# A change to a kernel

A Trainium2 kernel in Tile. Each change is traced through the code before it is run; then its result is given, and at the end why.

## The inputs

The reference program's inputs, by name, type and shape:

~~~text
L0_attn_x: float32 [1, 1024, 512]
L0_attn_Wq: float32 [4096, 512]
L0_attn_Wk: float32 [1024, 512]
L0_attn_Wv: float32 [1024, 512]
L0_attn_Wo: float32 [512, 4096]
L0_attn_q_norm_w: float32 [128]
L0_attn_k_norm_w: float32 [128]
L0_ffn_gate_w: int32 [512, 1792]
L0_ffn_gate_z: int32 [4, 1792]
L0_ffn_gate_s: float32 [4, 1792]
L0_ffn_up_w: int32 [512, 1792]
L0_ffn_up_z: int32 [4, 1792]
L0_ffn_up_s: float32 [4, 1792]
L0_ffn_down_w: int32 [1792, 512]
L0_ffn_down_z: int32 [14, 512]
L0_ffn_down_s: float32 [14, 512]
~~~

## The kernel

This version passes the check below.

~~~python
import math
from contextlib import ExitStack
import numpy as np
import concourse.bass as bass
import concourse.tile as tile
from concourse import mybir
from concourse.masks import make_identity
from concourse._compat import with_exitstack
F32 = mybir.dt.float32
F32R = mybir.dt.float32r
F16 = mybir.dt.float16
BF16 = mybir.dt.bfloat16
I32 = mybir.dt.int32
AF = mybir.ActivationFunctionType
ALU = mybir.AluOpType
AX = mybir.AxisListType
PSUM = bass.MemoryType.PSUM
DRAM = bass.MemoryType.DRAM
P = 128
S = 1024
DM = 512
H = 32
HKV = 8
NH = 4
HD = 128
FF = 1792
NI = FF // P
NT = S // P
HT = NT // 2
KT = DM // P
WARM = 40
QB = 256
NQT = QB // P
MAGIC = 0x5F3759DF
Q_SCALE = 2.0**11
P_SCALE = 2.0**14
V_SCALE = 2.0**14
FIRST_ORDER = (3, 2, 1, 0)
ORDER = (2, 3, 0, 1)
LAST_ORDER = (2, 3, 1, 0)
AV_LAG = 9
FINISH_BLOCK = 3
KEYS_BLOCK = 2
VALUES_BLOCK = 3
WO_SPLIT = 6
WO_LOAD = 10
GATE_LOADS = [25, 26, 28, 30]
GATE_SUMS = [27, 28, 30, 31]
GATE_STEP = 2
PF_BUFS = 5
P16_BUFS = 4
_START = 2 ** (-(2 ** (-(math.log2(H) - 3))))
SLOPES = np.array([_START * _START**i for i in range(H)], dtype=np.float32)
@with_exitstack
def attention_gated_by_ffn_kernel(ctx, tc, x, gu_w, gu_z, gu_s, dn_w, dn_z, dn_s, wq, wkv, wo, qnw, knw, out):
    nc = tc.nc
    ve, se, ge, te, sp = nc.vector, nc.scalar, nc.gpsimd, nc.tensor, nc.sync
    const = ctx.enter_context(tc.tile_pool(name="const", bufs=1))
    dram = ctx.enter_context(tc.tile_pool(name="scratch", bufs=1, space=DRAM))
    psum = ctx.enter_context(tc.tile_pool(name="psum", bufs=2, space=PSUM))
    def ps2(name):
        return psum.tile([P, 2, 512], F32, tag="s", name=name)
    def ps1(tag, name):
        return psum.tile([P, 512], F32, tag=tag, name=name)
    def rsqrt_seed(v, y):
        ve.tensor_scalar(y.bitcast(I32), v.bitcast(I32), 1, None, ALU.logical_shift_right)
        ve.tensor_scalar(y.bitcast(I32), y.bitcast(I32), -1, MAGIC, ALU.mult, ALU.add)
    def rsqrt(pool, v, y, name, meanwhile):
        t = pool.tile([P, v.shape[1]], F32, name=f"{name}_t")
        se.activation(y, v, AF.Sqrt)
        meanwhile()
        ve.reciprocal(y, y)
        ve.scalar_tensor_tensor(t, v, -0.5, y, ALU.mult, ALU.mult)
        ve.tensor_tensor(t, t, y, ALU.mult)
        ve.scalar_tensor_tensor(y, t, 1.5, y, ALU.add, ALU.mult)
    def split_r(src, hi, lo, meanwhile=lambda: None):
        se.copy(hi, src)
        meanwhile()
        ve.tensor_tensor(lo, src, hi.bitcast(F32), ALU.subtract)
    def mm3(ps, lhs, rhs, first, last):
        (lh, ll), (rh, rl) = lhs, rhs
        te.matmul(ps, lhsT=lh, rhs=rh, start=first, stop=False)
        te.matmul(ps, lhsT=lh, rhs=rl, start=False, stop=False)
        te.matmul(ps, lhsT=ll, rhs=rh, start=False, stop=last)
    ident = const.tile([P, P], F32, name="ident")
    make_identity(nc, ident)
    ones_bf = const.tile([P, P], BF16, name="ones_bf")
    ve.memset(ones_bf, 1.0)
    rv = const.tile([P, HKV], F32, name="rv")
    wn = const.tile([P, HD], F32, name="wn")
    cs = const.tile([P, 1], F32, name="cs")
    rc = const.tile([P, 1], F32, name="rc")
    kd = [dram.tile([NT, P, 2 * HD], F16, name=f"kd{g}") for g in range(HKV)]
    vd = [dram.tile([P, NT, 2 * HD], F16, name=f"vd{g}") for g in range(HKV)]
    qd = [dram.tile([NT, P, 2 * NH * HD], F16, name=f"qd{g}") for g in range(HKV)]
    ald = [dram.tile([1, 2 * HD], F32, name=f"ald{i}") for i in range(HKV // 2)]
    gd = dram.tile([NT, P, DM], F32, name="gd")
    left = ExitStack()
    xp = left.enter_context(tc.tile_pool(name="xnT", bufs=1))
    xth = xp.tile([P, KT, S], F32R, name="xth")
    xtl = xp.tile([P, KT, S], F32R, name="xtl")
    wp = left.enter_context(tc.tile_pool(name="w", bufs=1))
    wide = ctx.enter_context(tc.tile_pool(name="wide", bufs=2, side="right"))
    ffn = ExitStack()
    fp = ffn.enter_context(tc.tile_pool(name="ffn", bufs=1, side="right"))
    h = fp.tile([P, NI, S], F32, name="h")
    gp = ffn.enter_context(tc.tile_pool(name="gu", bufs=2, side="right"))
    gu_raw, gu_hl = {}, {}
    def gu_load(it):
        wi = gp.tile([P, KT, 256], I32, tag="wi", name=f"gui{it}")
        if it:
            sp.dma_start(wi, gu_w[it])
        else:
            sp.dma_start(wi[:, :, :P], gu_w[it][:, :, :P])
        zi = gp.tile([P, 256], I32, tag="zi", name=f"guz{it}")
        si = gp.tile([P, 256], F32, tag="si", name=f"gus{it}")
        sp.dma_start(zi, gu_z[:, it].unsqueeze(1).to_broadcast([KT, P // KT, 256]))
        sp.dma_start(si, gu_s[:, it].unsqueeze(1).to_broadcast([KT, P // KT, 256]))
        if not it:
            sp.dma_start(wi[:, :, P:], gu_w[it][:, :, P:])
        gu_raw[it] = (wi, zi, si)
    def gate_or_up(half):
        return slice(0, 256) if half is None else slice(half * P, half * P + P)
    def gu_subtract(it, half=None):
        if len(gu_raw[it]) == 3:
            gu_raw[it] += (gp.tile([P, KT, 256], F32, tag="wf", name=f"guf{it}"),)
        wi, zi, si, wf = gu_raw[it]
        c = gate_or_up(half)
        ve.tensor_tensor(wf[:, :, c], wi[:, :, c], zi[:, c].unsqueeze(1).to_broadcast(list(wf[:, :, c].shape)), ALU.subtract)
    def gu_scale(it, half=None):
        wi, zi, si, wf = gu_raw[it]
        c = gate_or_up(half)
        ge.tensor_tensor(wf[:, :, c], wf[:, :, c], si[:, c].unsqueeze(1).to_broadcast(list(wf[:, :, c].shape)), ALU.mult)
    def gu_dequant(it):
        gu_subtract(it)
        gu_scale(it)
    def gu_split(it, half=None, meanwhile=lambda: None):
        if it not in gu_hl:
            wh = gp.tile([P, KT, 256], F32R, tag="wh", name=f"guh{it}")
            wl = gp.tile([P, KT, 256], F32R, tag="wl", name=f"gul{it}")
            gu_hl[it] = (wh, wl)
        c = gate_or_up(half)
        wh, wl = gu_hl[it]
        split_r(gu_raw[it][3][:, :, c], wh[:, :, c], wl[:, :, c], meanwhile)
    def gu_products(it, tb, step=512):
        wh, wl = gu_hl[it]
        ps = ps2(f"gu_ps{it}_{tb}")
        for m in range(2):
            ws = slice(m * P, m * P + P)
            for c0 in range(0, 512, step):
                cols = slice(tb * 512 + c0, tb * 512 + c0 + step)
                early = step < 512 and tb + c0 == 0
                passes = ((wh, xth), (wh, xtl), (wl, xth)) if early else ((wh, xth), (wl, xth), (wh, xtl))
                for k, (w, xt) in enumerate(passes):
                    for j in range(KT):
                        te.matmul(
                            ps[:, m, c0 : c0 + step],
                            lhsT=w[:, j, ws],
                            rhs=xt[:, j, cols],
                            start=k + j == 0,
                            stop=k == 2 and j == KT - 1,
                        )
        return ps
    def gu_act(it, tb, ps):
        sg = gp.tile([P, 512], F32, tag="sg", name=f"sg{it}_{tb}")
        se.activation(sg, ps[:, 0, :], AF.Silu)
        ve.tensor_tensor(h[:, it, tb * 512 : tb * 512 + 512], sg, ps[:, 1, :], ALU.mult)
    mv = [const.tile([P, HT, 2], F32, name=f"mv{i}") for i in range(2)]
    rstd, xs, xn, xt_ps, st = {}, {}, {}, {}, {}
    def ln_load(t):
        if t < HT:
            xs[t] = gp.tile([P, DM], F32, tag="dsi" if t % 2 else "dzi", name=f"xs{t}")
        else:
            k = t - HT
            xs[t] = h[:, NI - 2 + k // 2, (k % 2) * DM : (k % 2 + 1) * DM]
        sp.dma_start(xs[t], x[t * P : (t + 1) * P, :])
    def ln_stats(t):
        st[t] = const.tile([P, 6], F32, tag="st", name=f"st{t}", bufs=3)
        ve.bn_stats(st[t], xs[t])
    def ln_moments(t):
        ve.bn_aggr(mv[t // HT][:, t % HT, :], st.pop(t))
    def ln_rstd(half, meanwhile=lambda: None):
        var = const.tile([P, HT], F32, name=f"var{half}")
        ve.tensor_scalar(var, mv[half][:, :, 1], 1e-5, None, ALU.add)
        rstd[half] = const.tile([P, HT], F32, name=f"rstd{half}")
        rsqrt(const, var, rstd[half], f"ln{half}", meanwhile)
    def ln_norm(t):
        half, r = divmod(t, HT)
        xn[t] = gp.tile([P, DM], F32, tag="hl" if t % 2 else "hh", name=f"xn{t}", bufs=3)
        ve.tensor_scalar(xn[t], xs[t], mv[half][:, r, 0:1], rstd[half][:, r : r + 1], ALU.subtract, ALU.mult)
    def ln_transpose(t):
        xt_ps[t] = ps1("o" if t % 2 else "m", f"xt_ps{t}").rearrange("p (j c) -> p j c", j=KT)
        src = xn[t].rearrange("p (c j) -> p j c", j=KT)
        for j in range(KT):
            te.transpose(xt_ps[t][:, j, :], src[:, j, :], ident)
    def ln_split(t):
        cols = slice(t * P, (t + 1) * P)
        split_r(xt_ps[t], xth[:, :, cols], xtl[:, :, cols])
    for t in range(HT):
        ln_load(t)
    gu_load(0)
    gu_load(1)
    for t in range(HT, NT):
        ln_load(t)
    warm = ps1("m", "warm")
    for i in range(WARM):
        te.transpose(warm[:, :P], ident, ident)
    for t in range(HT):
        ln_stats(t)
        if t:
            ln_moments(t - 1)
    ln_moments(HT - 1)
    ln_rstd(0, lambda: gu_subtract(0, 0))
    gu_scale(0, 0)
    for t in range(HT):
        ln_norm(t)
        ln_transpose(t)
    gu_subtract(0, 1)
    gu_scale(0, 1)
    gu_split(0, 0, lambda: (ln_split(0), ln_split(1)))
    ln_split(2)
    ln_split(3)
    gu_subtract(1, 0)
    gu_scale(1, 0)
    gu_split(0, 1)
    ps = gu_products(0, 0, 256)
    gu_subtract(1, 1)
    gu_scale(1, 1)
    gu_split(1, 0)
    for t in range(HT, NT):
        ln_stats(t)
        if t > HT:
            ln_moments(t - 1)
        if t == HT + 1:
            gu_split(1, 1)
    ln_moments(NT - 1)
    ln_rstd(1)
    for t in range(HT, NT):
        ln_norm(t)
    gu_act(0, 0, ps)
    ps = gu_products(1, 0)
    for t in range(HT, NT):
        ln_transpose(t)
        ln_split(t)
    gu_act(1, 0, ps)
    gu_load(2)
    gu_dequant(2)
    gu_act(0, 1, gu_products(0, 1, 256))
    gu_split(2)
    gu_act(1, 1, gu_products(1, 1))
    dn_raw, dn_w_hl, dn_h_hl = {}, {}, {}
    def dn_load(it):
        if it % 2 == 0:
            wi = gp.tile([P, 2, DM], I32, tag="wi", name=f"dni{it}")
            sp.dma_start(wi, dn_w[it * P : (it + 2) * P, :].rearrange("(t p) c -> p t c", p=P))
            wf = gp.tile([P, 2, DM], F32, tag="wf", name=f"dnf{it}")
            wh = gp.tile([P, 2, DM], F32R, tag="wh", name=f"dnh{it}")
            wl = gp.tile([P, 2, DM], F32R, tag="wl", name=f"dnl{it}")
            dn_raw["pair"] = (wi, wf, wh, wl)
        zi = gp.tile([P, DM], I32, tag="dzi", name=f"dnz{it}")
        si = gp.tile([P, DM], F32, tag="dsi", name=f"dns{it}")
        sp.dma_start(zi, dn_z[it].partition_broadcast(P))
        sp.dma_start(si, dn_s[it].partition_broadcast(P))
        dn_raw[it] = tuple(w[:, it % 2, :] for w in dn_raw["pair"]) + (zi, si)
    def dn_dequant(it):
        wi, wf, wh, wl, zi, si = dn_raw[it]
        ve.tensor_tensor(wf, wi, zi, ALU.subtract)
        ge.tensor_tensor(wf, wf, si, ALU.mult)
    def dn_split_w(it):
        wi, wf, wh, wl, zi, si = dn_raw.pop(it)
        split_r(wf, wh, wl)
        dn_w_hl[it] = (wh, wl)
    def dn_split_h(it, tb):
        hh = gp.tile([P, 512], F32R, tag="hh", name=f"hh{it}_{tb}", bufs=3)
        hl = gp.tile([P, 512], F32R, tag="hl", name=f"hl{it}_{tb}", bufs=3)
        split_r(h[:, it, tb * 512 : tb * 512 + 512], hh, hl)
        dn_h_hl[it, tb] = (hh, hl)
    qwb = wp.tile([P, HD], F32, name="qwb")
    kwb = wp.tile([P, HD], F32, name="kwb")
    wm = wp.tile([P, 1], F32, name="wm")
    def norm_weights():
        sp.dma_start(qwb, qnw.partition_broadcast(P))
        sp.dma_start(kwb, knw.partition_broadcast(P))
        ve.tensor_tensor(wn, qwb, kwb, ALU.mult)
        ve.tensor_reduce(wm, wn, AX.X, ALU.max, apply_absolute_value=True)
        ve.tensor_scalar(wm, wm, 1e-5, None, ALU.max)
        ve.tensor_scalar(cs, wm, 1.0 / (Q_SCALE * Q_SCALE * math.sqrt(HD)), None, ALU.mult)
        ve.reciprocal(rc, cs)
        ve.reciprocal(wm, wm)
        ve.tensor_scalar(wn, wn, wm, -Q_SCALE, ALU.mult, ALU.mult)
    clock, finishing = [0], {}
    def finish_step():
        for f in finishing.pop(clock[0], ()):
            f()
        clock[0] += 1
    def defer(steps, f):
        finishing.setdefault(clock[0] + steps, []).append(f)
    def spare(k, name):
        return ps2(name)[:, 0, :] if k else ps1("m", name)
    class Projection:
        def __init__(self, k, kind, i):
            self.k, self.kind, self.i, self.name = k, kind, i, f"{kind}{i}"
            self.n = NH if kind == "q" else 2
            self.f, self.ss, self.inv = {}, {}, {}
        def load(self, j):
            if j == 0:
                self.raw = wide.tile([P, KT, 512], F32, tag="wide", name=f"w{self.name}")
            sp.dma_start(self.raw[:, j], (wq if self.kind == "q" else wkv)[self.i, :, j])
        def squares(self):
            if self.kind == "kv":
                self.sq = wp.tile([P, KT, 256], BF16, tag="sq", name=f"sq{self.i}")
                se.activation(self.sq, self.raw[:, :, 256:512], AF.Square)
        def norms(self):
            if self.kind == "kv":
                pn = spare(self.k, f"n2_ps{self.i}")[:, :256]
                for j in range(KT):
                    te.matmul(pn, lhsT=ones_bf, rhs=self.sq[:, j, :], start=j == 0, stop=j == KT - 1)
                self.al = wp.tile([P, 256], F32, tag="al", name=f"al{self.i}")
                ve.tensor_scalar(self.al, pn, DM / V_SCALE**2, 1e-30, ALU.mult, ALU.max)
                rsqrt_seed(self.al, self.al)
        def scale(self):
            if self.kind == "kv":
                sp.dma_start(ald[self.i], self.al[0:1, :])
                wv = self.raw[:, :, 256:512]
                ve.tensor_tensor(wv, wv, self.al.unsqueeze(1).to_broadcast([P, KT, 256]), ALU.mult)
        def factors(self):
            if self.kind == "kv":
                self.ri = wp.tile([P, 2], F32, tag="ri", name=f"ri{self.i}")
                sp.dma_start(self.ri, ald[self.i].rearrange("o (i p) -> p (o i)", p=P))
        def undo(self):
            if self.kind == "kv":
                ve.reciprocal(self.ri, self.ri)
                ve.tensor_scalar(rv[:, 2 * self.i : 2 * self.i + 2], self.ri, 1.0 / P_SCALE, None, ALU.mult)
        def split(self, j):
            if j == 0:
                self.wh = wp.tile([P, KT, 512], F32R, tag="wh", name=f"wh_{self.name}", bufs=2)
                self.wl = wp.tile([P, KT, 512], F32R, tag="wl", name=f"wl_{self.name}", bufs=2)
            se.copy(self.wh[:, j], self.raw[:, j])
            ve.tensor_tensor(self.wl[:, j], self.raw[:, j], self.wh[:, j].bitcast(F32), ALU.subtract)
        def tile(self, t):
            n, half, r = self.n, t // HT, t % HT
            if r == 0:
                self.f[half] = fq.tile([P, HT, n, HD], F32, tag="f", name=f"f_{self.name}_{half}", bufs=3)
                self.ss[half] = fq.tile([P, HT, n], F32, tag="ss", name=f"ss_{self.name}_{half}", bufs=3)
                self.jk = wp.tile([P, NH, HD], BF16, tag="jk", name=f"jk_{self.name}_{half}")
            ps = ps1("o" if t % 2 else "m", f"ps_{self.name}_{t}")
            rows = slice(t * P, (t + 1) * P)
            for j in range(KT):
                mm3(ps, (xth[:, j, rows], xtl[:, j, rows]), (self.wh[:, j, :], self.wl[:, j, :]), j == 0, j == KT - 1)
            se.copy(self.f[half][:, r], ps[:, : n * HD].rearrange("p (g d) -> p g d", g=n))
            for i in range(n):
                se.activation(self.jk[:, i], ps[:, i * HD : (i + 1) * HD], AF.Square, accum_out=self.ss[half][:, r, i : i + 1])
            if self.kind == "kv":
                v16 = wp.tile([P, 2, 2, HD], F16, tag="v16", name=f"v16_{self.i}_{t}", bufs=3)
                vp = ps[:, 256:512].rearrange("p (g d) -> p g d", g=2)
                se.copy(v16[:, :, 0, :], vp)
                ve.tensor_tensor(v16[:, :, 1, :], vp, v16[:, :, 0, :], ALU.subtract)
                defer(1, lambda: self.store_values(t, v16))
        def store_values(self, t, v16):
            for i in range(2):
                sp.dma_start(vd[2 * self.i + i][:, t, :], v16[:, i].rearrange("p a d -> p (a d)"))
        def inverse(self, half):
            m = HT * self.n
            a = fq.tile([P, m], F32, tag="ms", name=f"ms_{self.name}_{half}")
            y = fq.tile([P, m], F32, tag="inv", name=f"inv_{self.name}_{half}")
            w = fq.tile([P, m], F32, tag="nwt", name=f"nwt_{self.name}_{half}")
            ve.tensor_scalar(a, self.ss[half].rearrange("p t g -> p (t g)"), 1.0 / HD, 1e-6, ALU.mult, ALU.add)
            rsqrt_seed(a, y)
            self.inv[half] = (y, a, w)
        def newton(self, half, last):
            y, a, w = self.inv[half]
            c = Q_SCALE if last and self.kind == "q" else 1.0
            ge.tensor_tensor(w, a, y, ALU.mult)
            ge.tensor_tensor(w, w, y, ALU.mult)
            ge.tensor_scalar(w, w, -0.5 * c, 1.5 * c, ALU.mult, ALU.add)
            ge.tensor_tensor(y, y, w, ALU.mult)
        def normalize(self, t):
            half, r, n = t // HT, t % HT, self.n
            f = self.f[half][:, r]
            ib = self.inv[half][0][:, n * r : n * r + n].unsqueeze(2).to_broadcast([P, n, HD])
            ge.tensor_tensor(f, f, ib, ALU.mult)
        def halves(self, t):
            f = self.f[t // HT][:, t % HT]
            n = self.n
            if self.kind == "q":
                a16 = fq.tile([P, 2, n, HD], F16, tag="a16", name=f"q16_{self.i}_{t}", bufs=5)
                hi, lo = a16[:, 0], a16[:, 1]
            else:
                a16 = fq.tile([P, 2, 2, HD], F16, tag="a16", name=f"k16_{self.i}_{t}", bufs=5)
                hi, lo = a16[:, :, 0, :], a16[:, :, 1, :]
                ve.tensor_tensor(f, f, wn.unsqueeze(1).to_broadcast([P, 2, HD]), ALU.mult)
            ve.tensor_copy(hi, f)
            ve.tensor_tensor(lo, f, hi, ALU.subtract)
            defer(2 if self.k == len(projections) - 1 else 1, lambda: self.transposed(t, a16))
        def transposed(self, t, a16):
            tr = fq.tile([P, 2 * self.n, P], F16, tag="tr", name=f"tr_{self.name}_{t}", bufs=5)
            sp.dma_start_transpose(tr, a16.rearrange("p a g d -> p (a g d)"))
            defer(4 if self.k == len(projections) - 1 else 2, lambda: self.store(t, tr))
        def store(self, t, tr):
            if self.kind == "q":
                sp.dma_start(qd[self.i][t], tr.rearrange("p c t -> p (c t)"))
            else:
                for i in range(2):
                    sp.dma_start(kd[2 * self.i + i][t], tr[:, 2 * i : 2 * i + 2].rearrange("p c t -> p (c t)"))
    projections = []
    for pr in range(HKV // 2):
        for kind, i in (("kv", pr), ("q", 2 * pr), ("q", 2 * pr + 1)):
            projections.append(Projection(len(projections), kind, i))
    def prepare(k, t):
        if k < len(projections):
            p = projections[k]
            if t == 0:
                p.squares()
            elif t == 1:
                p.norms()
            elif t == 3:
                p.scale()
            elif t == 5:
                p.factors()
            elif t == 7:
                p.undo()
            if p.kind == "q" and 2 <= t < 6:
                p.split(t - 2)
            elif p.kind == "kv" and 4 <= t < 6:
                p.split(2 * t - 8)
                p.split(2 * t - 7)
    for it in range(2, NI):
        if it < 2 + 2 * KT:
            projections[(it - 2) // KT].load((it - 2) % KT)
        elif it == 2 + 2 * KT:
            norm_weights()
        if NI - 5 <= it < NI - 1:
            prepare(0, it - NI + 5)
        if it + 1 < NI:
            gu_load(it + 1)
            gu_dequant(it + 1)
        else:
            dn_load(0)
            dn_load(1)
            dn_dequant(0)
        gu_act(it, 0, gu_products(it, 0))
        if it + 1 < NI:
            gu_split(it + 1)
        else:
            dn_split_w(0)
            dn_split_h(0, 0)
        gu_act(it, 1, gu_products(it, 1))
    acc = {}
    for it in range(NI):
        for tb in range(2):
            if it == 0 and tb == 0:
                acc[0] = [ps1("o" if i % 2 else "m", f"dn_ps0_{i}") for i in range(4)]
            elif it == 0:
                pair = [ps2(f"dn_ps1_{i}") for i in range(2)]
                acc[1] = [pair[i // 2][:, i % 2, :] for i in range(4)]
            if tb == 0:
                if it + 2 < NI:
                    dn_load(it + 2)
                dn_split_h(it, 1)
                if it + 1 < NI:
                    dn_dequant(it + 1)
            elif it + 1 < NI:
                dn_split_h(it + 1, 0)
                dn_split_w(it + 1)
            wh, wl = dn_w_hl[it]
            hh, hl = dn_h_hl.pop((it, tb))
            for i in range(4):
                c = slice(i * P, i * P + P)
                mm3(acc[tb][i], (hh[:, c], hl[:, c]), (wh, wl), it == 0, it == NI - 1)
            if it >= NI - 4 and tb:
                prepare(0, 8 - NI + it)
            if it == NI - 1:
                for i in range(4):
                    go = h[:, i, tb * 512 : tb * 512 + 512]
                    se.activation(go, acc[tb][i], AF.Silu)
                    sp.dma_start(gd[tb * 4 + i], go)
    ffn.close()
    fq = ctx.enter_context(tc.tile_pool(name="finish", bufs=2, side="right"))
    ap1 = ctx.enter_context(tc.tile_pool(name="attn1", bufs=2, side="right"))
    nrel = ap1.tile([P, S], F32, name="nrel", bufs=1)
    ge.iota(nrel, pattern=[[-1, S]], base=S - P, channel_multiplier=1, allow_small_or_imprecise_dtypes=True)
    ge.affine_select(nrel, nrel, pattern=[[-1, S]], compare_op=ALU.is_ge, fill=1e20, base=S - P, channel_multiplier=1)
    def queue_half(p, half):
        last = p is projections[-1]
        def due(steps, i, f):
            t = half * HT + i
            c = TILES - early + BS * (NB * (1 + t // 2) + FINISH_BLOCK) + 4 * (t % 2) if last else clock[0] + i
            finishing.setdefault(c + steps, []).append(f)
        due(0, 0, lambda: p.inverse(half))
        for i in range(3):
            due((i + 1) // 2, 0, lambda i=i: p.newton(half, i == 2))
        for i in range(HT):
            t = half * HT + i
            due(4, i, lambda t=t: p.halves(t))
            due(2, i, lambda t=t: p.normalize(t))
    NB = S // QB
    blocks = [(g, qb) for g in range(HKV) for qb in (FIRST_ORDER if g == 0 else ORDER if g < HKV - 1 else LAST_ORDER)]
    units = [(g, qb, hh) for g, qb in blocks for hh in range(NH)]
    kT, vT, qT, woh, wol = {}, {}, {}, {}, {}
    trel, pT, oT, wor = {}, {}, {}, {}
    def load_keys(g):
        kT[g] = ap1.tile([P, NT, 2, P], F16, tag="kT", name=f"kT{g}")
        sp.dma_start(kT[g].rearrange("p t a k -> p t (a k)"), kd[g].rearrange("t p c -> p t c"))
    def load_values(g):
        vT[g] = ap1.tile([P, NT, 2, HD], F16, tag="vT", name=f"vT{g}")
        sp.dma_start(vT[g].rearrange("p t a d -> p t (a d)"), vd[g])
    def load_queries(g, qb):
        qT[g, qb] = ap1.tile([P, NQT, 2, NH, P], F16, tag="qT", name=f"qT{g}_{qb}")
        sp.dma_start(
            qT[g, qb].rearrange("p t a g q -> p t (a g q)"), qd[g][qb * NQT : (qb + 1) * NQT].rearrange("t p c -> p t c")
        )
    def load_wo(g, i):
        wor[g, i] = late[0].tile([P, DM], F32, tag="wor", name=f"wor{g}_{i}", bufs=2)
        sp.dma_start(wor[g, i], wo[(g * NH + i) * HD : (g * NH + i + 1) * HD, :])
    def split_wo(g, i):
        woh[g, i] = late[0].tile([P, DM], F32R, tag="woh", name=f"woh{g}_{i}", bufs=5)
        wol[g, i] = late[0].tile([P, DM], F32R, tag="wol", name=f"wol{g}_{i}", bufs=5)
        raw = wor.pop((g, i))
        se.copy(woh[g, i], raw)
        ge.tensor_tensor(wol[g, i], raw, woh[g, i].bitcast(F32), ALU.subtract)
    def relative(u):
        g, qb, hh = units[u]
        w = QB * (qb + 1)
        trel[u] = ap1.tile([P, S], F32, tag="trel", name=f"trel{u}")
        ge.tensor_scalar(trel[u][:, S - w :], nrel[:, S - w :], rc, float(SLOPES[g * NH + hh]), ALU.mult, ALU.mult)
    s_ps, pf, rows16, p16, av_ps, op_ps = {}, {}, {}, {}, {}, {}
    def scores(u, qt):
        g, qb, hh = units[u]
        w = (NQT * qb + qt + 1) * P
        ps = ps2(f"s{u}_{qt}").rearrange("p a c -> p (a c)")
        q = qT[g, qb][:, qt]
        for c0 in range(0, w, 512):
            c1 = min(w, c0 + 512)
            kt = kT[g][:, c0 // P : c1 // P]
            mm3(ps[:, c0:c1], (q[:, 0, hh, :], q[:, 1, hh, :]), (kt[:, :, 0, :], kt[:, :, 1, :]), True, True)
        s_ps[u, qt] = ps[:, :w]
    def exponentials(u, qt):
        ps = s_ps.pop((u, qt))
        w = ps.shape[1]
        if qt == 0:
            rows16[u] = [ap1.tile([P, NQT], F32, tag=f"row{k}", name=f"row{k}_{u}", bufs=4) for k in range(4)]
        least, total, inverse, scale = rows16[u]
        p = ap1.tile([P, S], F32, tag="pf", name=f"pf{u}_{qt}", bufs=PF_BUFS)[:, :w]
        c = slice(qt, qt + 1)
        ve.tensor_tensor_reduce(p, ps, trel[u][:, S - w :], cs, 3e38, ALU.add, ALU.min, least[:, c])
        se.activation(p, p, AF.Exp, bias=least[:, c], scale=-1.0, accum_out=total[:, c])
        pf[u, qt] = p.rearrange("p (t k) -> p t k", k=P)
    def split_hi(u, qt):
        least, total, inverse, scale = rows16[u]
        if qt == 0:
            ve.reciprocal(inverse, total)
            se.activation(scale, inverse, AF.Copy, scale=P_SCALE)
        nk = pf[u, qt].shape[1]
        p16[u, qt] = ap1.tile([P, NT, 2, P], F16, tag="p16", name=f"p16_{u}_{qt}", bufs=P16_BUFS)[:, :nk]
        se.activation(p16[u, qt][:, :, 0, :], pf[u, qt], AF.Copy, scale=scale[:, qt : qt + 1])
    def split_lo(u, qt):
        p, h16 = pf.pop((u, qt)), p16.pop((u, qt))
        nk = p.shape[1]
        if qt == 0:
            pool, tag = (wide, "wide") if u % 4 < 2 else (late[0], "pT")
            pT[u] = pool.tile([P, NT, 2, QB], F16, tag=tag, name=f"pT{u}", bufs=2)
        hi, lo, scale = h16[:, :, 0, :], h16[:, :, 1, :], rows16[u][3][:, qt : qt + 1]
        ve.scalar_tensor_tensor(lo, p, scale, hi, ALU.mult, ALU.subtract)
        sp.dma_start_transpose(
            pT[u][:, :nk, :, qt * P : qt * P + P].rearrange("p t a q -> p (t a) q"), h16.rearrange("p t a k -> p (t a k)")
        )
    def values(u, part, between):
        g, qb, hh = units[u]
        nk = NQT * (qb + 1)
        if part == 0:
            av_ps[u] = ps1("o", f"av{u}")[:, :QB]
        ps = av_ps[u]
        per = nk // NQT
        for kt in range(part * per, part * per + per):
            if kt % per == per - 1:
                between()
            c0 = max(0, kt - NQT * qb) * P
            mm3(
                ps[:, c0:],
                (vT[g][:, kt, 0, :], vT[g][:, kt, 1, :]),
                (pT[u][:, kt, 0, c0:], pT[u][:, kt, 1, c0:]),
                kt == 0,
                kt == nk - 1,
            )
    def heads_hi(u):
        oh = late[0].tile([P, QB], F32R, tag="oh", name=f"oh{u}", bufs=8)
        ol = late[0].tile([P, QB], F32R, tag="ol", name=f"ol{u}", bufs=8)
        g = units[u][0]
        se.activation(oh, av_ps[u], AF.Copy, scale=rv[:, g : g + 1])
        oT[u] = (oh, ol)
    def heads_lo(u):
        oh, ol = oT[u]
        g = units[u][0]
        ve.scalar_tensor_tensor(ol, av_ps.pop(u), rv[:, g : g + 1], oh.bitcast(F32), ALU.mult, ALU.subtract)
    nb = len(units) // NH
    def out_proj(b, i, part):
        if part == 0:
            op_ps[b, i] = last_ps[i] if b == nb - 1 else ps1("m", f"op{b}_{i}")
        oh, ol = oT[b * NH + part]
        g = blocks[b][0]
        cols = slice(i * P, i * P + P)
        mm3(op_ps[b, i], (oh[:, cols], ol[:, cols]), (woh[g, part], wol[g, part]), part == 0, part == NH - 1)
    gates = {}
    def gate_load(b):
        g, qb = blocks[b]
        gx = fq.tile([P, 2, NQT, DM], F32, tag="f", name=f"gx{qb}", bufs=3)
        t0 = qb * NQT
        sp.dma_start(gx[:, 0], gd[t0 : t0 + NQT].rearrange("t p c -> p t c"))
        sp.dma_start(gx[:, 1], x[t0 * P : (t0 + NQT) * P, :].rearrange("(t p) c -> p t c", p=P))
        gates[b] = gx
    def gate_partial(b, i):
        g, qb = blocks[b]
        gx, yt = gates[b], y_[0][:, qb * NQT + i, :]
        ge.tensor_tensor(yt, yt, gx[:, 0, i], ALU.mult)
        ge.tensor_tensor(yt, yt, gx[:, 1, i], ALU.add)
    def accumulate(b, i):
        g, qb = blocks[b]
        ps = op_ps.pop((b, i))
        t = qb * NQT + i
        yt = y_[0][:, t, :]
        if g == 0:
            ve.tensor_copy(yt, ps)
        elif g < HKV - 1:
            ve.tensor_tensor(yt, yt, ps, ALU.add)
        else:
            gt = gates[b][:, 0, i]
            ve.tensor_tensor(gt, gt, ps, ALU.mult)
            (ge if (b, i) == (nb - 2, NQT - 1) else ve).tensor_tensor(gt, gt, yt, ALU.add)
            sp.dma_start(out[t * P : (t + 1) * P, :], gt)
    order = [(u, qt) for u in range(len(units)) for qt in range(NQT)]
    nn, BS = len(order), NH * NQT
    late, y_ = [], []
    TILES = NT * len(projections)
    def at(n):
        return order[n] if 0 <= n < nn else None
    def step(n):
        nonlocal last_ps
        if n < nn:
            u, qt = order[n]
            g, qb, hh = units[u]
            if qt == 0 and u + 1 < len(units):
                relative(u + 1)
            b = u // NH
            if qt == 0 and hh == 1 and b + 1 < nb:
                load_queries(*blocks[b + 1])
            if qt == 0 and hh == 3 and g + 1 < HKV:
                if b % NB == KEYS_BLOCK:
                    load_keys(g + 1)
                elif b % NB == VALUES_BLOCK:
                    load_values(g + 1)
            scores(u, qt)
        done = at(n - AV_LAG - 1)
        done = done[0] if done and done[1] == NQT - 1 else None
        if done is not None:
            heads_hi(done)
        for stage, lag in ((exponentials, 1), (split_hi, NQT + 1), (split_lo, NQT + 2)):
            if at(n - lag):
                stage(*at(n - lag))
        if done is not None:
            heads_lo(done)
        b, r = divmod(n - AV_LAG - BS - 2, BS)
        if 0 <= b < nb - 1 and r % NH == NH - 1 and n < nn + AV_LAG + 1:
            accumulate(b, r // NH)
        finish_step()
        m = n - AV_LAG - BS - 1
        def project():
            b, r = divmod(m, BS)
            if 0 <= b < nb - 1:
                out_proj(b, *divmod(r, NH))
        if at(n - AV_LAG):
            values(*at(n - AV_LAG), project)
        else:
            project()
        if done is not None and done // NH == nb - 1:
            if done % NH == 0:
                last_ps = [ps2(f"op_last{i}")[:, 0, :] for i in range(NQT)]
            for i in range(NQT):
                out_proj(nb - 1, i, done % NH)
            if done % NH == NH - 1:
                accumulate(nb - 2, NQT - 1)
                for i in range(NQT):
                    accumulate(nb - 1, i)
        b, r = divmod(n - AV_LAG, BS)
        if r == 2 and b in GATE_LOADS:
            gate_load(nb - NB + GATE_LOADS.index(b))
        if b in GATE_SUMS and 0 <= r - GATE_STEP < NQT:
            gate_partial(nb - NB + GATE_SUMS.index(b), r - GATE_STEP)
        for lead, act in ((WO_SPLIT, split_wo), (WO_LOAD, load_wo)):
            w, r = divmod(m + lead, NB * BS)
            if 0 <= w < HKV and r in range(0, 2 * NH, 2):
                act(w, r // 2)
    last_ps = None
    early = 0
    for k, p in enumerate(projections):
        if k == len(projections) - 3:
            load_keys(0)
            load_values(0)
            load_queries(*blocks[0])
            relative(0)
        for t in range(NT):
            prepare(k + 1, t)
            if k + 2 < len(projections) and t < KT:
                projections[k + 2].load(t)
            p.tile(t)
            finish_step()
            if t % HT == HT - 1:
                queue_half(p, t // HT)
            if k >= len(projections) - 2 and t % 2 == 0:
                step(early)
                early += 1
    left.close()
    late.append(ctx.enter_context(tc.tile_pool(name="attn2", bufs=2)))
    y_.append(late[0].tile([P, NT, DM], F32, name="y", bufs=1))
    for n in range(early, nn + AV_LAG + 1):
        step(n)
def kernel(**inputs):
    import concourse.bacc as bacc
    from concourse.bass_utils import run_bass_kernel_spmd
    a = {n: np.asarray(v) for n, v in inputs.items()}
    gu = np.stack([a["L0_ffn_gate_w"].reshape(P, KT, NI, P), a["L0_ffn_up_w"].reshape(P, KT, NI, P)], axis=3)
    wq = a["L0_attn_Wq"].T.reshape(P, KT, HKV, NH * HD)
    wk = a["L0_attn_Wk"].T.reshape(P, KT, HKV // 2, 2 * HD)
    wv = a["L0_attn_Wv"].T.reshape(P, KT, HKV // 2, 2 * HD)
    def pairs(n):
        return np.stack([a[f"L0_ffn_gate_{n}"].reshape(KT, NI, P), a[f"L0_ffn_up_{n}"].reshape(KT, NI, P)], axis=2).reshape(KT, NI, 2 * P)
    laid = {
        "x": a["L0_attn_x"].reshape(S, DM),
        "gu_w": gu.transpose(2, 0, 1, 3, 4).reshape(NI, P, KT, 2 * P),
        "gu_z": pairs("z"),
        "gu_s": pairs("s"),
        "dn_w": a["L0_ffn_down_w"],
        "dn_z": a["L0_ffn_down_z"],
        "dn_s": a["L0_ffn_down_s"],
        "wq": wq.transpose(2, 0, 1, 3),
        "wkv": np.concatenate([wk, wv], axis=3).transpose(2, 0, 1, 3),
        "wo": a["L0_attn_Wo"].T,
        "qnw": a["L0_attn_q_norm_w"],
        "knw": a["L0_attn_k_norm_w"],
    }
    nc = bacc.Bacc("TRN2", target_bir_lowering=False, num_devices=1)
    arrays, args = {}, []
    for name, v in laid.items():
        v = np.ascontiguousarray(v)
        arrays[f"in_{name}"] = v
        args.append(nc.dram_tensor(f"in_{name}", v.shape, mybir.dt.from_np(v.dtype), kind="ExternalInput").ap())
    args.append(nc.dram_tensor("out_y", (S, DM), F32, kind="ExternalOutput").ap())
    ET = mybir.EngineType
    with tile.TileContext(nc) as tc, tc.manual_schedule(engines={ET.PE, ET.DVE, ET.Activation, ET.Pool, ET.SP}):
        attention_gated_by_ffn_kernel(tc, *args)
    r = run_bass_kernel_spmd(nc, [arrays], core_ids=[0])
    return np.asarray(r.results[0]["out_y"]).reshape(1, S, DM)
~~~

## The check

Each version is built for the chip and then run in the instruction-level simulator with its race detector on. The run must end, and the outputs must be finite and agree with the reference within bounds. A version can fail by a data race, a semaphore race, a deadlock, NaN or inf, wrong values, a read of memory that it has not written, or a refusal by the build. The simulator fills memory that was never written with NaN and refuses most reads of bytes that still belong to an earlier tile. Tile gives a tile its slot at its first write; tiles of one tag take their slots in the order in which the code first writes them, while other ready work may be reordered; a deadlock over slots is found when the kernel is built.

## Change 1, to the kernel above

~~~diff
--- before.py
+++ after.py
@@ -57,11 +57,11 @@
     ve, se, ge, te, sp = nc.vector, nc.scalar, nc.gpsimd, nc.tensor, nc.sync
     const = ctx.enter_context(tc.tile_pool(name="const", bufs=1))
     dram = ctx.enter_context(tc.tile_pool(name="scratch", bufs=1, space=DRAM))
-    psum = ctx.enter_context(tc.tile_pool(name="psum", bufs=2, space=PSUM))
+    psum = []
     def ps2(name):
-        return psum.tile([P, 2, 512], F32, tag="s", name=name)
+        return psum[0].tile([P, 2, 512], F32, tag="s", name=name)
     def ps1(tag, name):
-        return psum.tile([P, 512], F32, tag=tag, name=name)
+        return psum[0].tile([P, 512], F32, tag=tag, name=name)
     def rsqrt_seed(v, y):
         ve.tensor_scalar(y.bitcast(I32), v.bitcast(I32), 1, None, ALU.logical_shift_right)
         ve.tensor_scalar(y.bitcast(I32), y.bitcast(I32), -1, MAGIC, ALU.mult, ALU.add)
@@ -90,6 +90,7 @@
     wn = const.tile([P, HD], F32, name="wn")
     cs = const.tile([P, 1], F32, name="cs")
     rc = const.tile([P, 1], F32, name="rc")
+    gsT = const.tile([P, NI, 2, KT], F32, name="gsT")
     kd = [dram.tile([NT, P, 2 * HD], F16, name=f"kd{g}") for g in range(HKV)]
     vd = [dram.tile([P, NT, 2 * HD], F16, name=f"vd{g}") for g in range(HKV)]
     qd = [dram.tile([NT, P, 2 * NH * HD], F16, name=f"qd{g}") for g in range(HKV)]
@@ -105,66 +106,109 @@
     fp = ffn.enter_context(tc.tile_pool(name="ffn", bufs=1, side="right"))
     h = fp.tile([P, NI, S], F32, name="h")
     gp = ffn.enter_context(tc.tile_pool(name="gu", bufs=2, side="right"))
-    gu_raw, gu_hl = {}, {}
+    fpsum = ffn.enter_context(tc.tile_pool(name="ffn_psum", bufs=4, space=PSUM))
+    def pair(name):
+        return fpsum.tile([P, 2, 512], F32, tag="pair", name=name)
+    gu_raw, gu_int = {}, {}
+    z16 = gp.tile([NI, KT * 256], F16, name="z16", bufs=1)
+    pick = gp.tile([NI, NI, P], F16, name="pick", bufs=1)
+    def gu_zeros():
+        zt = gp.tile([NI, KT, 256], I32, tag="wi", name="zt", bufs=3)
+        sp.dma_start(zt, gu_z.rearrange("k n c -> n k c"))
+        ge.tensor_copy(pick, ident[:NI, :NI].unsqueeze(2).to_broadcast([NI, NI, P]))
+        ge.tensor_copy(z16, zt.rearrange("n k c -> n (k c)"))
     def gu_load(it):
-        wi = gp.tile([P, KT, 256], I32, tag="wi", name=f"gui{it}")
+        wi = gp.tile([P, KT, 256], I32, tag="wi", name=f"gui{it}", bufs=3)
         if it:
             sp.dma_start(wi, gu_w[it])
         else:
-            sp.dma_start(wi[:, :, :P], gu_w[it][:, :, :P])
-        zi = gp.tile([P, 256], I32, tag="zi", name=f"guz{it}")
-        si = gp.tile([P, 256], F32, tag="si", name=f"gus{it}")
-        sp.dma_start(zi, gu_z[:, it].unsqueeze(1).to_broadcast([KT, P // KT, 256]))
-        sp.dma_start(si, gu_s[:, it].unsqueeze(1).to_broadcast([KT, P // KT, 256]))
-        if not it:
-            sp.dma_start(wi[:, :, P:], gu_w[it][:, :, P:])
-        gu_raw[it] = (wi, zi, si)
-    def gate_or_up(half):
-        return slice(0, 256) if half is None else slice(half * P, half * P + P)
-    def gu_subtract(it, half=None):
-        if len(gu_raw[it]) == 3:
-            gu_raw[it] += (gp.tile([P, KT, 256], F32, tag="wf", name=f"guf{it}"),)
-        wi, zi, si, wf = gu_raw[it]
-        c = gate_or_up(half)
-        ve.tensor_tensor(wf[:, :, c], wi[:, :, c], zi[:, c].unsqueeze(1).to_broadcast(list(wf[:, :, c].shape)), ALU.subtract)
-    def gu_scale(it, half=None):
-        wi, zi, si, wf = gu_raw[it]
-        c = gate_or_up(half)
-        ge.tensor_tensor(wf[:, :, c], wf[:, :, c], si[:, c].unsqueeze(1).to_broadcast(list(wf[:, :, c].shape)), ALU.mult)
-    def gu_dequant(it):
-        gu_subtract(it)
-        gu_scale(it)
-    def gu_split(it, half=None, meanwhile=lambda: None):
-        if it not in gu_hl:
-            wh = gp.tile([P, KT, 256], F32R, tag="wh", name=f"guh{it}")
-            wl = gp.tile([P, KT, 256], F32R, tag="wl", name=f"gul{it}")
-            gu_hl[it] = (wh, wl)
-        c = gate_or_up(half)
-        wh, wl = gu_hl[it]
-        split_r(gu_raw[it][3][:, :, c], wh[:, :, c], wl[:, :, c], meanwhile)
-    def gu_products(it, tb, step=512):
-        wh, wl = gu_hl[it]
-        ps = ps2(f"gu_ps{it}_{tb}")
+            for m in range(2):
+                sp.dma_start(wi[:, :, m * P : m * P + P], gu_w[it][:, :, m * P : m * P + P])
+        gu_raw[it] = wi
+    def gu_spread(it):
+        ps = pair(f"z_ps{it}")
+        for k in range(2):
+            te.matmul(ps[:, k, :], lhsT=pick[:, it, :], rhs=z16[:, k * 512 : k * 512 + 512], start=True, stop=True)
+        gu_raw[it, "z"] = ps.rearrange("p a c -> p (a c)").rearrange("p (k c) -> p k c", k=KT)
+    def gu_subtract(it, m=None):
+        if it not in gu_int:
+            gu_int[it] = gp.tile([P, KT, 256], F32R, tag="wq", name=f"guq{it}", bufs=3)
+        c = slice(0, 256) if m is None else slice(m * P, m * P + P)
+        ve.tensor_tensor(gu_int[it][:, :, c], gu_raw[it][:, :, c], gu_raw[it, "z"][:, :, c], ALU.subtract)
+    gu_sums, behind = {}, []
+    def gu_scaled(unit, m, j, ps):
+        it, tb = unit
+        w = ps.shape[1]
+        if j == 0:
+            two = wp.tile([P, 2, S], F32, tag=("wh", "wl")[m], name=f"g{m}_{it}_{tb}", bufs=2)
+            for i in range(2):
+                gu_sums[unit, m, 2 * i] = two[:, i, :w]
+        a = gu_sums[unit, m, j - j % 2]
+        scale = gsT[:, it, m, j : j + 1]
+        if j % 2 == 0:
+            se.activation(a, ps, AF.Copy, scale=scale)
+        else:
+            ve.scalar_tensor_tensor(a, ps, scale, a, ALU.mult, ALU.add)
+    def gu_total(unit, m):
+        a = gu_sums[unit, m, 0]
+        ge.tensor_tensor(a, a, gu_sums.pop((unit, m, 2)), ALU.add)
+    def gu_gate(unit):
+        a = gu_sums[unit, 0, 0]
+        se.activation(a, a, AF.Silu)
+    def gu_h(unit):
+        it, tb = unit
+        cols = slice(0, S) if tb is None else slice(tb * 512, tb * 512 + 512)
+        ve.tensor_tensor(h[:, it, cols], gu_sums.pop((unit, 0, 0)), gu_sums.pop((unit, 1, 0)), ALU.mult)
+    def gu_finish(k):
+        if behind:
+            (gu_gate, gu_h)[k](behind[0])
+    def gu_unit(it, tb, subtract=None, first=False):
+        unit = (it, tb)
+        w = gu_int[it]
+        if subtract is not None:
+            gu_spread(subtract)
+        gu_finish(0)
         for m in range(2):
             ws = slice(m * P, m * P + P)
-            for c0 in range(0, 512, step):
-                cols = slice(tb * 512 + c0, tb * 512 + c0 + step)
-                early = step < 512 and tb + c0 == 0
-                passes = ((wh, xth), (wh, xtl), (wl, xth)) if early else ((wh, xth), (wl, xth), (wh, xtl))
-                for k, (w, xt) in enumerate(passes):
-                    for j in range(KT):
-                        te.matmul(
-                            ps[:, m, c0 : c0 + step],
-                            lhsT=w[:, j, ws],
-                            rhs=xt[:, j, cols],
-                            start=k + j == 0,
-                            stop=k == 2 and j == KT - 1,
-                        )
-        return ps
-    def gu_act(it, tb, ps):
-        sg = gp.tile([P, 512], F32, tag="sg", name=f"sg{it}_{tb}")
-        se.activation(sg, ps[:, 0, :], AF.Silu)
-        ve.tensor_tensor(h[:, it, tb * 512 : tb * 512 + 512], sg, ps[:, 1, :], ALU.mult)
+            banks = {}
+            for j in range(KT):
+                if tb is None:
+                    banks[j] = pair(f"gu_ps{it}_{m}_{j}")
+                    for x in (xth, xtl):
+                        for k in range(2):
+                            te.matmul(
+                                banks[j][:, k, :], lhsT=w[:, j, ws], rhs=x[:, j, k * 512 : k * 512 + 512], start=x is xth, stop=x is xtl
+                            )
+                    banks[j] = banks[j].rearrange("p a c -> p (a c)")
+                else:
+                    if j % 2 == 0:
+                        both = pair(f"gu_ps{it}_{tb}_{m}_{j}")
+                    banks[j] = both[:, j % 2, :]
+                    if not (first and m == 0):
+                        for x in (xth, xtl):
+                            te.matmul(
+                                banks[j], lhsT=w[:, j, ws], rhs=x[:, j, tb * 512 : tb * 512 + 512], start=x is xth, stop=x is xtl
+                            )
+                    elif j == KT - 1:
+                        for c in (0, 256):
+                            for x in (xth, xtl):
+                                for i in range(KT):
+                                    te.matmul(
+                                        banks[i][:, c : c + 256], lhsT=w[:, i, ws], rhs=x[:, i, c : c + 256], start=x is xth, stop=x is xtl
+                                    )
+                if m == 0 and j == 1 and subtract is not None:
+                    gu_subtract(subtract)
+                    if subtract + 3 < NI:
+                        gu_load(subtract + 3)
+                if not (first and m == 0):
+                    gu_scaled(unit, m, j, banks[j])
+                elif j == KT - 1:
+                    for i in range(KT):
+                        gu_scaled(unit, m, i, banks[i])
+                if m == 0 and j == 1:
+                    gu_finish(1)
+            gu_total(unit, m)
+        behind[:] = [unit]
     mv = [const.tile([P, HT, 2], F32, name=f"mv{i}") for i in range(2)]
     rstd, xs, xn, xt_ps, st = {}, {}, {}, {}, {}
     def ln_load(t):
@@ -187,75 +231,73 @@
     def ln_norm(t):
         half, r = divmod(t, HT)
         xn[t] = gp.tile([P, DM], F32, tag="hl" if t % 2 else "hh", name=f"xn{t}", bufs=3)
+        if half:
+            if r == 0:
+                shift = const.tile([P, HT], F32, name="shift")
+                ve.scalar_tensor_tensor(shift, mv[half][:, :, 0], -1.0, rstd[half], ALU.mult, ALU.mult)
+                xn["shift"] = shift
+            se.activation(xn[t], xs[t], AF.Identity, bias=xn["shift"][:, r : r + 1], scale=rstd[half][:, r : r + 1])
+            return
         ve.tensor_scalar(xn[t], xs[t], mv[half][:, r, 0:1], rstd[half][:, r : r + 1], ALU.subtract, ALU.mult)
     def ln_transpose(t):
-        xt_ps[t] = ps1("o" if t % 2 else "m", f"xt_ps{t}").rearrange("p (j c) -> p j c", j=KT)
-        src = xn[t].rearrange("p (c j) -> p j c", j=KT)
+        xt_ps[t] = pair(f"xt_ps{t}")[:, 0, :].rearrange("p (j c) -> p j c", j=KT)
         for j in range(KT):
-            te.transpose(xt_ps[t][:, j, :], src[:, j, :], ident)
+            te.transpose(xt_ps[t][:, j, :], xn[t][:, j * P : j * P + P], ident)
     def ln_split(t):
         cols = slice(t * P, (t + 1) * P)
         split_r(xt_ps[t], xth[:, :, cols], xtl[:, :, cols])
+    sp.dma_start(gsT, gu_s.rearrange("p n m k -> p (n m k)"))
     for t in range(HT):
         ln_load(t)
+        if t == 1:
+            gu_zeros()
     gu_load(0)
-    gu_load(1)
     for t in range(HT, NT):
         ln_load(t)
-    warm = ps1("m", "warm")
+    gu_load(1)
+    gu_load(2)
+    warm = pair("warm")[:, 0, :]
     for i in range(WARM):
         te.transpose(warm[:, :P], ident, ident)
+    gu_spread(0)
     for t in range(HT):
         ln_stats(t)
         if t:
             ln_moments(t - 1)
     ln_moments(HT - 1)
     ln_rstd(0, lambda: gu_subtract(0, 0))
-    gu_scale(0, 0)
     for t in range(HT):
         ln_norm(t)
         ln_transpose(t)
     gu_subtract(0, 1)
-    gu_scale(0, 1)
-    gu_split(0, 0, lambda: (ln_split(0), ln_split(1)))
-    ln_split(2)
-    ln_split(3)
-    gu_subtract(1, 0)
-    gu_scale(1, 0)
-    gu_split(0, 1)
-    ps = gu_products(0, 0, 256)
-    gu_subtract(1, 1)
-    gu_scale(1, 1)
-    gu_split(1, 0)
+    for t in range(HT):
+        ln_split(t)
+    gu_load(3)
+    gu_unit(0, 0, 1, True)
     for t in range(HT, NT):
         ln_stats(t)
         if t > HT:
             ln_moments(t - 1)
-        if t == HT + 1:
-            gu_split(1, 1)
     ln_moments(NT - 1)
     ln_rstd(1)
+    gu_unit(1, 0, 2)
     for t in range(HT, NT):
         ln_norm(t)
-    gu_act(0, 0, ps)
-    ps = gu_products(1, 0)
+        ln_transpose(t)
+    gu_unit(2, 0)
     for t in range(HT, NT):
-        ln_transpose(t)
         ln_split(t)
-    gu_act(1, 0, ps)
-    gu_load(2)
-    gu_dequant(2)
-    gu_act(0, 1, gu_products(0, 1, 256))
-    gu_split(2)
-    gu_act(1, 1, gu_products(1, 1))
+    gu_unit(0, 1)
+    gu_unit(1, 1)
+    gu_unit(2, 1, 3)
     dn_raw, dn_w_hl, dn_h_hl = {}, {}, {}
     def dn_load(it):
         if it % 2 == 0:
-            wi = gp.tile([P, 2, DM], I32, tag="wi", name=f"dni{it}")
+            wi = gp.tile([P, 2, DM], I32, tag="wi", name=f"dni{it}", bufs=3)
             sp.dma_start(wi, dn_w[it * P : (it + 2) * P, :].rearrange("(t p) c -> p t c", p=P))
-            wf = gp.tile([P, 2, DM], F32, tag="wf", name=f"dnf{it}")
-            wh = gp.tile([P, 2, DM], F32R, tag="wh", name=f"dnh{it}")
-            wl = gp.tile([P, 2, DM], F32R, tag="wl", name=f"dnl{it}")
+            wf = wi.bitcast(F32)
+            wh = gp.tile([P, 2, DM], F32R, tag="wq", name=f"dnh{it}", bufs=3)
+            wl = gp.tile([P, 2, DM], F32R, tag="dwl", name=f"dnl{it}")
             dn_raw["pair"] = (wi, wf, wh, wl)
         zi = gp.tile([P, DM], I32, tag="dzi", name=f"dnz{it}")
         si = gp.tile([P, DM], F32, tag="dsi", name=f"dns{it}")
@@ -296,7 +338,7 @@
     def defer(steps, f):
         finishing.setdefault(clock[0] + steps, []).append(f)
     def spare(k, name):
-        return ps2(name)[:, 0, :] if k else ps1("m", name)
+        return ps2(name)[:, 0, :] if k else pair(name)[:, 0, :]
     class Projection:
         def __init__(self, k, kind, i):
             self.k, self.kind, self.i, self.name = k, kind, i, f"{kind}{i}"
@@ -424,35 +466,28 @@
             elif p.kind == "kv" and 4 <= t < 6:
                 p.split(2 * t - 8)
                 p.split(2 * t - 7)
-    for it in range(2, NI):
-        if it < 2 + 2 * KT:
-            projections[(it - 2) // KT].load((it - 2) % KT)
-        elif it == 2 + 2 * KT:
+    for it in range(3, NI):
+        if it < 3 + 2 * KT:
+            projections[(it - 3) // KT].load((it - 3) % KT)
+        elif it == 3 + 2 * KT:
             norm_weights()
+        gu_unit(it, None, it + 1 if it + 1 < NI else None)
         if NI - 5 <= it < NI - 1:
             prepare(0, it - NI + 5)
-        if it + 1 < NI:
-            gu_load(it + 1)
-            gu_dequant(it + 1)
-        else:
+        if it == NI - 1:
             dn_load(0)
             dn_load(1)
             dn_dequant(0)
-        gu_act(it, 0, gu_products(it, 0))
-        if it + 1 < NI:
-            gu_split(it + 1)
-        else:
+            gu_finish(0)
+            gu_finish(1)
             dn_split_w(0)
             dn_split_h(0, 0)
-        gu_act(it, 1, gu_products(it, 1))
     acc = {}
     for it in range(NI):
         for tb in range(2):
-            if it == 0 and tb == 0:
-                acc[0] = [ps1("o" if i % 2 else "m", f"dn_ps0_{i}") for i in range(4)]
-            elif it == 0:
-                pair = [ps2(f"dn_ps1_{i}") for i in range(2)]
-                acc[1] = [pair[i // 2][:, i % 2, :] for i in range(4)]
+            if it == 0:
+                two = [pair(f"dn_ps{tb}_{i}") for i in range(2)]
+                acc[tb] = [two[i // 2][:, i % 2, :] for i in range(4)]
             if tb == 0:
                 if it + 2 < NI:
                     dn_load(it + 2)
@@ -475,6 +510,7 @@
                     se.activation(go, acc[tb][i], AF.Silu)
                     sp.dma_start(gd[tb * 4 + i], go)
     ffn.close()
+    psum.append(ctx.enter_context(tc.tile_pool(name="psum", bufs=2, space=PSUM)))
     fq = ctx.enter_context(tc.tile_pool(name="finish", bufs=2, side="right"))
     ap1 = ctx.enter_context(tc.tile_pool(name="attn1", bufs=2, side="right"))
     nrel = ap1.tile([P, S], F32, name="nrel", bufs=1)
@@ -717,22 +753,21 @@
     import concourse.bacc as bacc
     from concourse.bass_utils import run_bass_kernel_spmd
     a = {n: np.asarray(v) for n, v in inputs.items()}
-    gu = np.stack([a["L0_ffn_gate_w"].reshape(P, KT, NI, P), a["L0_ffn_up_w"].reshape(P, KT, NI, P)], axis=3)
-    wq = a["L0_attn_Wq"].T.reshape(P, KT, HKV, NH * HD)
-    wk = a["L0_attn_Wk"].T.reshape(P, KT, HKV // 2, 2 * HD)
-    wv = a["L0_attn_Wv"].T.reshape(P, KT, HKV // 2, 2 * HD)
-    def pairs(n):
-        return np.stack([a[f"L0_ffn_gate_{n}"].reshape(KT, NI, P), a[f"L0_ffn_up_{n}"].reshape(KT, NI, P)], axis=2).reshape(KT, NI, 2 * P)
+    gu = np.stack([a["L0_ffn_gate_w"].reshape(KT, P, NI, P), a["L0_ffn_up_w"].reshape(KT, P, NI, P)], axis=3)
+    gs = np.stack([a["L0_ffn_gate_s"].reshape(KT, NI, P), a["L0_ffn_up_s"].reshape(KT, NI, P)], axis=2)
+    wq = a["L0_attn_Wq"].T.reshape(KT, P, HKV, NH * HD)
+    wk = a["L0_attn_Wk"].T.reshape(KT, P, HKV // 2, 2 * HD)
+    wv = a["L0_attn_Wv"].T.reshape(KT, P, HKV // 2, 2 * HD)
     laid = {
         "x": a["L0_attn_x"].reshape(S, DM),
-        "gu_w": gu.transpose(2, 0, 1, 3, 4).reshape(NI, P, KT, 2 * P),
-        "gu_z": pairs("z"),
-        "gu_s": pairs("s"),
+        "gu_w": gu.transpose(2, 1, 0, 3, 4).reshape(NI, P, KT, 2 * P),
+        "gu_z": np.stack([a["L0_ffn_gate_z"].reshape(KT, NI, P), a["L0_ffn_up_z"].reshape(KT, NI, P)], axis=2).reshape(KT, NI, 2 * P),
+        "gu_s": gs.transpose(3, 1, 2, 0),
         "dn_w": a["L0_ffn_down_w"],
         "dn_z": a["L0_ffn_down_z"],
         "dn_s": a["L0_ffn_down_s"],
-        "wq": wq.transpose(2, 0, 1, 3),
-        "wkv": np.concatenate([wk, wv], axis=3).transpose(2, 0, 1, 3),
+        "wq": wq.transpose(2, 1, 0, 3),
+        "wkv": np.concatenate([wk, wv], axis=3).transpose(2, 1, 0, 3),
         "wo": a["L0_attn_Wo"].T,
         "qnw": a["L0_attn_q_norm_w"],
         "knw": a["L0_attn_k_norm_w"],
~~~

### Trace

1. The diff, hunk by hunk.
- `psum = []`: `ps1`/`ps2` resolve to a pool appended after `ffn.close()`.
- `gsT`: const tile [128,14,2,4] F32, 448 bytes per partition.
- New `fpsum`, one tag `pair`, `bufs=4`, tile [128,2,512] F32 (two banks). New `z16`, `pick`; tag `wi` goes to 3 slots. Tags `zi`, `si`, `wf`, `sg` and the gu pool's `wh`/`wl` go; `wq` (3) comes.
- `gu_unit` and its helpers replace products, split and act. Sums sit in `wp` tags `wh`/`wl`.
- Second-half `ln_norm` moves to the Scalar engine; `ln_transpose` uses `pair` and contiguous columns.
- The prologue is reordered.
- `dn_load`: `wf = wi.bitcast(F32)`, tags `wq` and `dwl`. `spare(0)` and the down accumulators use `pair`.
- The host layouts change from row p*4+j to row j*128+p.

2. Does `psum[0]` get used while the list is empty? Before `ffn.close()` the users of PSUM are warm, `gu_spread`, `gu_unit`, `ln_transpose`, `norms` of projection 0 and the down accumulators. All call `pair`; `spare` gives `pair(name)[:, 0, :] if not k`. `Projection.tile` and `scores` run after the append. `fpsum` takes 4*2 = 8 banks and is closed before `psum` takes 4+2+2 = 8. Closed.

3. Host layout. `gu` is (KT,P,NI,2,P), transposed (2,1,0,3,4) to (NI,P,KT,2,P), so w[p,j] is row j*128+p. The transposes read `xn[t][:, j * P : j * P + P]`, the same rows. `wq` and `wkv` use (2,1,0,3), the same rows again. Each quantisation group is 128 rows, now exactly index j. The old code broadcast zeros over 32 partitions of four rows each, also 128 rows. `gs.transpose(3,1,2,0)` gives [p,n,m,k], read as `gsT[:, it, m, j : j + 1]` with output partition = column. Values agree.

4. Zero points. `pick[n,it,p]` is `ident[n,it]`, so the product picks row `it` of `z16`; k = 0,1 fill one 512-column bank each. The (k c) view gives [128,4,256]. `gu_subtract` has one PSUM input, the legal number for VectorE. Small integer zeros and differences are exact; their range is set by inputs not printed. The DMA into `gsT` has a 4-D destination and a 2-D source of the same 112 elements per partition; the earlier DMA into `zi` ([128,256] from [4,32,256]) was accepted, so matching shapes are not demanded.

5. Accumulation flags. In the `first` path, c=0 starts four banks with xth and then adds xtl, before c=256 starts in them. The Trainium skill's PSUM page says a first matmul clears bits over the bank, not data; the c=0 groups are complete by then. In the `None` path each k has its own bank. Closed.

6. SBUF slots. `wi`: zt, gui0, gui1, then gui2 reuses zt after the `z16` copy; gui3 reuses gui0 after `gu_subtract(0, 1)`; gui4 follows `gu_subtract(1)`. `wq`: guq3 is written in `gu_unit(2, 1, 3)` and reuses guq0, whose last matmul is in `gu_unit(0, 1)`, earlier. Sums: two slots per tag; unit u is released by `gu_finish(1)` in unit u+1, before unit u+2 asks. The gu pool falls from 60 KiB to about 57.5 KiB, so space is no question.

7. `pair` slots, first half. Order of first writes: warm, z_ps0, xt_ps0, xt_ps1, xt_ps2, xt_ps3. xt_ps2 takes warm's slot. Does xt_ps3 hang on z_ps0, whose last reader `gu_subtract(0, 1)` is written after the transposes? That subtraction is on VectorE, behind `ln_norm(0..3)`, which need no PE result from these transposes. VectorE reaches it, the slot frees, xt_ps3 proceeds. The splits of xt_ps0..3 are written before `gu_unit(0, 0, 1, True)`, so z_ps1 and the unit's pairs find slots.

8. `pair` slots, units (0,0) and (1,0). Unit (0,0): z_ps1 plus two pairs for m=0, three in all; VectorE frees z_ps1 at j=1 and `gu_scaled` frees the rest. Unit (1,0) does the same with z_ps2, freed by `gu_subtract(2)`. All its pairs are read by code written before the next transposes.

9. Second half. The lines are `ln_norm(t)` / `ln_transpose(t)` for t=4..7, then `gu_unit(2, 0)`, then `ln_split(t)` for t=4..7. Each transpose calls `pair(f"xt_ps{t}")[:, 0, :]`: half of the tile is used but a whole slot is taken. After t=7 all four slots hold xt_ps4, 5, 6, 7. Their only readers are the `se.copy` and the subtraction inside `ln_split`.

10. Does `gu_unit(2, 0)` need a slot first? `subtract` is None, so no z pair. At m=0, j=0 it calls `both = pair("gu_ps2_0_0_0")` and PE's next matmul writes it: a fifth pair. PE must wait for a release, hence for `ln_split(4)` or a later split. On the Scalar engine the written order is the gate of (1,0), then `se.activation(a, ps, AF.Copy, scale=scale)` of unit (2,0) j=0, and so on, and only then `se.copy` of `ln_split(4)`. That activation reads the bank PE cannot write. VectorE likewise holds `scalar_tensor_tensor` for j=1 ahead of the splits' subtractions.

11. Could the splits be lifted ahead? They are ready once the transposes finish, so a free scheduler could lift them. The kernel is built under `tc.manual_schedule(engines={ET.PE, ET.DVE, ET.Activation, ET.Pool, ET.SP})`, which names every engine involved; the hand-placed `meanwhile` calls fit engines that keep code order. Under code order the cycle is PE matmul → slot of xt_ps4..7 → `se.copy` → earlier activation → the same matmul. No DMA or timing breaks it.

12. Remaining places. `gu_unit(it, None, it + 1)` uses one z pair and eight pairs in turn, each read at once; the last unit takes no z pair. `norms` of projection 0 takes one at it=10 and reads it at once. The down phase takes exactly four pairs after the last unit, and `prepare(0, 4..7)` asks for none. `wf` overwrites `wi` element for element, and its slot lives until `dn_split_w`. `gu_finish(0)` and `gu_finish(1)` write h[:,13] before the down phase reads it. `xs` of 4..7 sit in h[:,12..13], overwritten only by late units. No further fault.

13. Weighing. Arithmetic, layouts, flags and space close. The one fault is step 10: four slots filled by xt_ps4..7 and a fifth pair asked for before any of their readers in code order. If engines keep code order it is certain and found when slots are assigned at build. The doubt left is whether the manual schedule lets ready splits pass blocked activations. The forecast is a deadlock over the `pair` slots.

Verdict before the run: it deadlocks (chance of passing: 17 in 100).

### Result

The version deadlocked.

~~~text
DeadlockException: Deadlock detected!
Tile gui6_520 (needed by I-521, InstDMACopy from kernel.py::123) is waiting for a slot of tag 'wi' of pool 'gu' (bufs=3); all of that tag's slots are held by gui3_256, gui4_264, gui5_339.
Tile gu_ps2_0_0_0_398 (needed by I-399, InstMatmult from kernel.py::189) is waiting for a slot of tag 'pair' of pool 'ffn_psum' (bufs=4); all of that tag's slots are held by xt_ps4_371, xt_ps5_378, xt_ps6_385, xt_ps7_392.
If the tiles on a line above must be live at the same time, raise bufs= for their tag or give some of them another tag.
  line 783, in kernel: with tile.TileContext(nc) as tc, tc.manual_schedule(engines={ET.PE, ET.DVE, ET.Activation, ET.Pool, ET.SP}):
~~~

## Trying a fix

Step 10 found this: `gu_ps2_0_0_0_398`, needed by I-399, is its fifth pair, and `xt_ps4_371` to `xt_ps7_392` hold the four slots. The `wi` line is a consequence: `gui6_520` needs `gu_subtract(3)`, written after `gu_unit(2, 0)`, to free `gui3_256`.

~~~diff
--- before.py
+++ after.py
@@ -284,7 +284,7 @@
     for t in range(HT, NT):
         ln_norm(t)
-        ln_transpose(t)
     gu_unit(2, 0)
     for t in range(HT, NT):
+        ln_transpose(t)
         ln_split(t)
     gu_unit(0, 1)
~~~

`gu_unit(2, 0)` now meets slots whose readers are all written earlier, and each late transpose is followed by its split. The four normalised tiles still fit: `hh` and `hl` have three slots each, and the two needed again were read by the first transposes. No tile grows. `gui6` gets its slot after `gu_subtract(3)`. The remaining risk is a fault in the down phase or in values that the deadlock hid. Chance of passing: 83 in 100.

The patched version passed the check.

The run confirms that moving the late transposes behind `gu_unit(2, 0)` removes both waits and that no second fault shows in the check; the patched version was not run on a chip. The patch cures the fault. It gives up the chance for the transposes of t = 4..7 to run ahead of that unit's products. Moving the `ln_split` loop in front of the unit would also break the wait; no run tested that.

## Why change 1 failed

A tile's first write needs a free slot of its tag, so where all of them are held, the reader that must free one must not stand behind work that waits for that write. The rule comes from the check's account of slots and from the message. Where the engines keep code order, it is enough that the readers are written before the new request; a reader written after it is safe too if neither it nor anything ahead of it on its engine waits for that request, as with `gu_subtract(0, 1)` in step 7. That `tc.manual_schedule` keeps code order is likely; the message does not state it.

Before the change, `ln_split(t)` followed each late `ln_transpose(t)` at once, and the transposes used tags "o" and "m" while the products used "s".

On a chip. The build stops while the instructions are being ordered, so no program exists and nothing reaches a chip.

On a chip. The build stops while the instructions are being ordered, so no program exists and nothing reaches a chip.

The trace in hindsight. Steps 9 and 10 decided it, and both hold. Step 11 rested on a guess about `tc.manual_schedule`; the deadlock fits code order and shows that ready splits did not rescue the build. The trace did not foresee the gui6 wait, which is a consequence. The patched version bears out what steps 2 to 6, 8 and 12 closed on layouts, flags and space, as far as the check goes. It leaves the early transposes of step 7 unchanged, and the failing build had already passed that point, since xt_ps4 to xt_ps7 had their slots.

To carry over. When several tiles of one PSUM tag are written before a unit that draws on the same tag, count the slots still held at the unit's first matmul, and check that none of the readers that must free a slot stands, on its engine, behind work that waits for that matmul. Readers written before the unit meet this.
